# A change to a kernel

A Trainium2 kernel in raw Bass. Each change is traced through the code before it is run; then its result is given, and at the end why.

## The inputs

From the reference program:

~~~python
kernel_name = 'mk_decoder_postln_d1_seqx_r2_6d5044'
~~~

The reference program's inputs, by name, type and shape:

~~~text
x: float32 [8, 512, 512]
ctx_1024: float32 [8, 512, 512]
mask_BxS2_bk0: bool [8, 512]
L0_attn_qkv_w: float32 [512, 1536]
L0_attn_qkv_b: float32 [1536]
L0_attn_out_w: float32 [512, 512]
L0_attn_out_b: float32 [512]
L0_attn_norm1_w: float32 [512]
L0_attn_norm2_w: float32 [512]
L0_attn_mlp_w1: float32 [512, 2048]
L0_attn_mlp_b1: float32 [2048]
L0_attn_mlp_w2: float32 [2048, 512]
L0_attn_mlp_b2: float32 [512]
L0_xattn_ln_x_g: float32 [512]
L0_xattn_ln_x_b: float32 [512]
L0_xattn_ln_l_g: float32 [512]
L0_xattn_ln_l_b: float32 [512]
L0_xattn_q_gamma: float32 [64]
L0_xattn_k_gamma: float32 [64]
L0_xattn_W_q: float32 [512, 512]
L0_xattn_W_kv: float32 [512, 1024]
L0_xattn_W_out: float32 [512, 512]
L0_xattn_b_out: float32 [512]
L0_ffn_w_int8: int32 [512, 512]
L0_ffn_weight_scale: float32 []
L0_ffn_bias: float32 [512]
~~~

## The kernel

This version passes the check below. Parts that the changes do not touch are left out, as marked.

~~~python
from contextlib import ExitStack
import concourse.bass as bass
from concourse import mybir
F32 = mybir.dt.float32
F32R = mybir.dt.float32r
BF16 = mybir.dt.bfloat16
I32 = mybir.dt.int32
ACT = mybir.ActivationFunctionType
ALU = mybir.AluOpType
AX = mybir.AxisListType.X
P = 128
B, L, E = 8, 512, 512
TT = L // P
FT = E // P
H1, D1 = 16, 32
CH = P // D1
NC = H1 // CH
FF = 4 * E
GT = FF // P
H2, D2 = 8, 64
KV = 2 * L
KT = KV // P
SC = L + (L - P) + (L - 2 * P) + (L - 3 * P)
ROUND = 1.5 * 2 ** 23
def plan_banks(fills, before):
    per_turn = fills_of([bank for _, bank in fills])
    at, seen = {}, [0] * 8
    for name, bank in fills:
        at[name] = (bank, seen[bank])
        seen[bank] += 1
    def bank_of(name):
        return at[name][0]
    def count(name, i):
        bank, n = at[name]
        return before[bank] + i * per_turn[bank] + n + 1
    def count_first(bank, i):
        return before[bank] + i * per_turn[bank] + 1
    after = [before[k] + B * per_turn[k] for k in range(8)]
    return bank_of, count, count_first, after
def fills_of(banks):
    banks = list(banks)
    return [banks.count(k) for k in range(8)]
def plus(a, b):
    return [p + q for p, q in zip(a, b)]
def rows(dram, i):
    return dram[bass.ds(i * L, L), :].rearrange("(t p) e -> p t e", p=P)
# ... lines 47 to 50 left out
def layer_norm(sb, sem, tag, tiles, eps=1e-5):
# ... lines 52 to 54 left out
    rstd = sb(f"{tag}_rstd", [P, tiles])
# ... lines 56 to 59 left out
    rstd_ready = sem(f"{tag}_rstd_ready")
    preset = sem(f"{tag}_exponent_set")
    def measure(dve, x, t, i):
        dve.bn_stats(stats[:, t, :], x).then_inc(stats_ready, 1)
    def aggregate(dve, i):
# ... lines 65 to 69 left out
        dve.tensor_scalar(var[:, :], mean_var[:, :, 1], eps, None, ALU.add).then_inc(var_ready, 1)
    def prepare(pool):
        pool.memset(minus_half[:, :], -0.5).then_inc(preset, 1)
        pool.wait_ge(preset, 1)
    def power(pool, i):
        pool.wait_ge(var_ready, i + 1)
        pool.tensor_tensor(rstd[:, :], var[:, :], minus_half[:, :], ALU.pow).then_inc(rstd_ready, 1)
    def apply(dve, out, x, t, i):
        if t == 0:
            dve.wait_ge(rstd_ready, i + 1)
        return dve.tensor_scalar(out, x, mean_var[:, t, 0:1], rstd[:, t:t + 1], ALU.subtract, ALU.mult)
    return {"measure": measure, "aggregate": aggregate, "prepare": prepare, "power": power, "apply": apply}
def three_products(pe, out, lhs, rhs, first, last):
    (lh, ll), (rh, rl) = lhs, rhs
    pe.matmul(out, ll, rh, start=first, stop=False)
    pe.matmul(out, lh, rl, start=False, stop=False)
    return pe.matmul(out, lh, rh, start=False, stop=last)
# ... lines 87 to 126 stand in the diff
        bank = [ctx.enter_context(nc.psum_tensor(f"a_bank{k}", [P, 512], F32)) for k in range(8)]
        w_qkv_h = sb("w_qkv_h", [P, FT, 3 * E], F32R)
        w_qkv_l = sb("w_qkv_l", [P, FT, 3 * E], F32R)
# ... lines 130 to 132 left out
        table = sb("table", [P, L])
        w_norm = sb("w_norm", [P, FT])
        b_qk = sb("b_qk", [P, 2 * FT])
        b_v = sb("b_v", [P, E])
        b_out = sb("b_out", [P, E])
        minus_half = sb("minus_half", [P, TT])
# ... lines 139 to 161 stand in the diff
        loaded = sem("a_constants_loaded")
        preset = sem("a_constants_set")
        w_loaded = [sem(f"a_weights_loaded{s}") for s in range(2)]
        w_rounded = sem("a_weights_high_ready")
        w_split = sem("a_weights_split")
        x_loaded = sem("a_x_loaded")
        r_loaded = sem("a_residual_loaded")
        ss_ready = sem("a_squares_summed")
        ms_ready = sem("a_mean_square_ready")
        rstd_ready = sem("a_rstd_ready")
        rb_ready = sem("a_residual_ready")
        xs_ready = sem("a_x_scaled")
        xh_ready = sem("a_xT_high_ready")
        qh_ready = sem("a_q_high_ready")
# ... lines 176 to 181 stand in the diff
        pl_ready = sem("a_p_low_ready")
        on_step = sem("a_normalization_step")
        ch_ready = sem("a_c_high_ready")
# ... lines 185 to 191 stand in the diff
        pieces = []
        for f in range(FT):
            for c in (slice(0, SW), slice(SW, 3 * E)):
                pieces.append((qkv_w[f * P:(f + 1) * P, c], w_qkv_h[:, f, c], w_qkv_l[:, f, c]))
        for f in range(0, FT, SW // E):
            src = out_w[f * P:(f + SW // E) * P, :].rearrange("(k p) n -> p k n", p=P)
            pieces.append((src, w_out_h[:, f:f + SW // E, :], w_out_l[:, f:f + SW // E, :]))
        def staged(s, like):
            if len(like.shape) == 2:
                return stage[:, s % 2, 0:like.shape[1]]
# ... lines 202 to 211 stand in the diff
            for dst, src in consts:
                sp.dma_start(dst, src, allow_slow_non_contiguous=True).then_inc(loaded, 16)
            for s, (src, hi, _) in enumerate(pieces):
                if s >= 2:
                    sp.wait_ge(w_split, s - 1)
# ... lines 217 to 245 stand in the diff
                pool.wait_ge(ms_ready, i + 1)
# ... lines 247 to 297 stand in the diff
            for s, (_, hi, _) in enumerate(pieces):
                act.wait_ge(w_loaded[s % 2], 16 * (s // 2 + 1))
# ... lines 300 to 358 stand in the diff
            for k in range(8):
                dve.sem_inc(free[k], 1)
# ... lines 361 to 370 stand in the diff
                                         in1=xT_h[:, f, :].bitcast(F32), op0=ALU.mult, op1=ALU.subtract).then_inc(free[b], 1)
            def values(t, b, i, filled):
                dve.wait_ge(full[b], filled)
# ... lines 374 to 382 stand in the diff
                dve.wait_ge(w_rounded, s + 1)
# ... lines 384 to 438 stand in the diff
                        if m == 0:
                            dve.wait_ge(rb_ready, i * TT + TT)
                        dve.tensor_tensor(R[:, m, :], bank[bank_of(n)][:, :], R[:, m, :], ALU.add)\
                           .then_inc(free[bank_of(n)], 1)
        @block.tensor
        def _(pe):
            pe.wait_ge(loaded, 16 * len(consts))
            def turn_input(f, b, i, emptied):
                pe.wait_ge(free[b], emptied)
                pe.wait_ge(xs_ready, i * TT + TT)
                for t in range(TT):
                    ins = pe.transpose(bank[b][:, t * P:(t + 1) * P], X[:, t, f * P:(f + 1) * P], ident[:, :])
                ins.then_inc(full[b], 1)
            def project_values(t, b, emptied):
                pe.wait_ge(free[b], emptied)
                c, w = slice(t * P, (t + 1) * P), slice(2 * E, 3 * E)
                for f in range(FT):
# ... lines 456 to 461 stand in the diff
                pe.wait_ge(free[f], start[f] + 2)
# ... lines 463 to 506 stand in the diff
                        ins.then_inc(full[bank_of(n)], 1)
# ... lines 508 to 515 stand in the diff
                        if m == 0:
                            pe.wait_ge(c_ready, i * NC + NC)
                        c = slice(m * P, (m + 1) * P)
                        for f in range(FT):
                            ins = three_products(pe, bank[bank_of(n)][:, :], (cT_h[:, f, c], cT_l[:, f, c]),
                                                 (w_out_h[:, f, :], w_out_l[:, f, :]), f == 0, f == FT - 1)
                        ins.then_inc(full[bank_of(n)], 1)
    return after
def mlp_phase(nc, sem, banks, x, h_d, norm2_w, mlp_w1, mlp_b1, mlp_w2, mlp_b2, ident_d, x1_d):
    RING = 4
    LAG = 2
    SW = 1024
    fills = [(f"g{g}", 4 + g % 4) for g in range(GT)] + [(f"x{f}", 4 + f) for f in range(FT)]
    fills += [(f"y{t}", t) for t in range(TT)]
    full, free, start = banks
    bank_of, count, count_first, after = plan_banks(fills, plus(start, fills_of(4 + f for f in range(FT))))
    with ExitStack() as ctx:
        def sb(name, shape, dt=F32):
            return ctx.enter_context(nc.sbuf_tensor("m_" + name, shape, dt))
        bank = [ctx.enter_context(nc.psum_tensor(f"m_bank{k}", [P, 512], F32)) for k in range(8)]
# ... lines 536 to 545 left out
        R = sb("R", [P, TT, E])
        HS = sb("HS", [P, TT, E])
        squares = sb("squares", [P, E])
        ss = sb("ss", [P, TT])
        ms = sb("ms", [P, TT])
        rstd = sb("rstd", [P, TT])
        xT_h = sb("xT_h", [P, FT, L], F32R)
        xT_l = sb("xT_l", [P, FT, L], F32R)
# ... lines 554 to 559 left out
        norm = layer_norm(sb, sem, "m_norm", TT)
        loaded = sem("m_constants_loaded")
        preset = sem("m_exponent_set")
# ... lines 563 to 566 left out
        x_loaded = sem("m_x_loaded")
        ss_ready = sem("m_squares_summed")
        ms_ready = sem("m_mean_square_ready")
        rstd_ready = sem("m_rstd_ready")
# ... lines 571 to 581 left out
        for k in range(FT):
            for s in range(FF // SW):
                c = slice(s * SW, (s + 1) * SW)
                pieces.append((mlp_w1[k * P:(k + 1) * P, c], w1_h[:, k, c], w1_l[:, k, c]))
        for k in range(0, GT, SW // E):
            src = mlp_w2[k * P:(k + SW // E) * P, :].rearrange("(k p) n -> p k n", p=P)
            pieces.append((src, w2_h[:, k:k + SW // E, :], w2_l[:, k:k + SW // E, :]))
# ... lines 589 to 592 left out
        def _(sp):
# ... lines 594 to 596 left out
            sp.dma_start(H[:, :, :], rows(h_d, 0)).then_inc(h_loaded, 16)
            for s, (src, hi, _) in enumerate(pieces):
# ... lines 599 to 603 left out
            with sp.Fori(0, B) as i:
                sp.wait_ge(x1_stored, i * 16 + 1)
                sp.dma_start(R[:, :, :], rows(x, i)).then_inc(x_loaded, 16)
                sp.wait_ge(hs_ready, i * TT + TT)
                sp.wait_ge(rh_ready, i * TT + TT)
                sp.dma_start(H[:, :, :], rows(h_d, (i + 1) % B)).then_inc(h_loaded, 16)
                sp.wait_ge(x1_ready, i * TT + TT)
                sp.dma_start(rows(x1_d, i), R[:, :, :]).then_inc(x1_stored, 16)
# ... lines 612 to 614 left out
        def _(pool):
            pool.memset(minus_half[:, :], -0.5).then_inc(preset, 1)
            norm["prepare"](pool)
            pool.wait_ge(preset, 1)
            pool.wait_ge(loaded, 16 * 4)
            def invert(i):
                pool.wait_ge(ms_ready, i + 1)
                pool.tensor_tensor(rstd[:, :], ms[:, :], minus_half[:, :], ALU.pow).then_inc(rstd_ready, 1)
            def low(g, i):
                pool.wait_ge(gh_ready, i * GT + g + 1)
                pool.tensor_tensor(g_l[:, g % RING, :], g_f[:, g % RING, :], g_h[:, g % RING, :].bitcast(F32),
                                   ALU.subtract).then_inc(gl_ready, 1)
            invert(0)
            with pool.Fori(0, B) as i:
                for g in range(GT):
                    low(g, i)
                    if g == 3:
                        pool.wait_ge(x_loaded, i * 16 + 16)
                        for t in range(TT):
                            pool.tensor_tensor(R[:, t, :], R[:, t, :], H[:, t, :], ALU.add).then_inc(rh_ready, 1)
                    if g == 4:
                        pool.wait_ge(rh_ready, i * TT + TT)
                        for t in range(TT):
                            pool.tensor_tensor(R[:, t, :], R[:, t, :], b2[:, :], ALU.add).then_inc(rb_ready, 1)
                    if g == 10:
                        invert(i + 1)
                norm["power"](pool, i)
        @block.scalar
        def _(act):
            act.wait_ge(loaded, 16 * 4)
            def square(i):
                act.wait_ge(h_loaded, i * 16 + 16)
                for t in range(TT):
                    if t:
                        act.wait_ge(ss_ready, i * TT + t)
                    act.activation(squares[:, :], H[:, t, :], ACT.Square, accum_out=ss[:, t:t + 1]).then_inc(ss_ready, 1)
            def evacuate(f, bank_full, count, i):
                act.wait_ge(bank_full, count)
                act.activation(xT_h[:, f, :], bank[4 + f][:, :], ACT.Copy, scale=w_norm[:, f:f + 1]).then_inc(xh_ready, 1)
# ... lines 654 to 673 left out
        def _(dve):
# ... lines 675 to 678 left out
            def scale(i):
                dve.wait_ge(ss_ready, i * TT + TT)
                dve.tensor_scalar(ms[:, :], ss[:, :], 1.0 / E, 1e-6, ALU.mult, ALU.add).then_inc(ms_ready, 1)
                dve.wait_ge(rstd_ready, i + 1)
                for t in range(TT):
                    dve.tensor_scalar(HS[:, t, :], H[:, t, :], rstd[:, t:t + 1], None, ALU.mult).then_inc(hs_ready, 1)
# ... lines 685 to 716 left out
        def _(pe):
            pe.wait_ge(loaded, 16 * 4)
            def transposes(f, i, bank_free):
                pe.wait_ge(free[4 + f], bank_free)
                pe.wait_ge(hs_ready, i * TT + TT)
                for t in range(TT):
                    ins = pe.transpose(bank[4 + f][:, t * P:(t + 1) * P], HS[:, t, f * P:(f + 1) * P], ident[:, :])
# ... lines 724 to 727 left out
            with pe.Fori(0, B) as i:
                def up(g):
# ... lines 730 to 736 left out
                    for f in range(FT):
                        ins = three_products(pe, out[:, :], (w1_h[:, f, c], w1_l[:, f, c]), (xT_h[:, f, :], xT_l[:, f, :]),
                                             f == 0, f == FT - 1)
                    ins.then_inc(full[bank_of(n)], 1)
                def down(g):
                    pe.wait_ge(gl_ready, i * GT + g + 1)
                    for t in range(TT):
# ... lines 744 to 747 left out
                        ins = three_products(pe, bank[bank_of(n)][:, :], (g_h[:, g % RING, c], g_l[:, g % RING, c]),
# ... lines 749 to 763 left out
def projection_phase(nc, sem, banks, x1_d, ctx_d, a, ident_d, q_d, k_d, v_d):
    N = 3 * TT
# ... lines 766 to 768 left out
    fills = [(f"r{n}", n % 4) for n in range(N)] + [(f"v{n}", 4 + n % 4) for n in range(KT)]
    fills += turned + [(f"rT{j}", j % 8) for j in range(N)]
    full, free, start = banks
    bank_of, count, _, after = plan_banks(fills, plus(start, fills_of(range(8))))
    with ExitStack() as ctx:
        def sb(name, shape, dt=F32):
            return ctx.enter_context(nc.sbuf_tensor("p_" + name, shape, dt))
        bank = [ctx.enter_context(nc.psum_tensor(f"p_bank{k}", [P, 512], F32)) for k in range(8)]
# ... lines 777 to 785 left out
        XL = sb("XL", [P, TT, E])
        XC = sb("XC", [P, TT, E])
# ... lines 788 to 790 left out
        cT_h = sb("cT_h", [P, FT, L], F32R)
        cT_l = sb("cT_l", [P, FT, L], F32R)
        R = sb("R", [P, N, W])
        ssq = sb("ssq", [P, N, H2])
        rms = sb("rms", [P, N, H2])
        qT_h = sb("qT_h", [P, FT, L], F32R)
        qT_l = sb("qT_l", [P, FT, L], F32R)
        kT_h = sb("kT_h", [P, FT, KV], F32R)
        kT_l = sb("kT_l", [P, FT, KV], F32R)
        V = sb("V", [P, KT, H2, 2, D2], F32R)
# ... lines 801 to 803 left out
        norm = layer_norm(sb, sem, "p_norm", 2 * TT)
        loaded = sem("p_constants_loaded")
        preset = sem("p_exponent_set")
# ... lines 807 to 810 left out
        x_loaded = sem("p_x1_loaded")
# ... lines 812 to 820 left out
        vh_ready = sem("p_values_high_ready")
# ... lines 822 to 1050 left out
def cross_phase(nc, sem, banks, x1_d, mask_d, a, ident_d, q_d, k_d, v_d, out_d):
    RING = 4
# ... lines 1053 to 1064 left out
        order = [("s", 0, t) for t in range(TT)] if opening else []
# ... lines 1066 to 1078 left out
        fills, ring = [], 0
        for what, m, k in order:
# ... lines 1081 to 1086 left out
    full, free, start = banks
# ... lines 1088 to 1095 left out
        bank_of, count, _, _ = plan_banks(fills, before)
# ... lines 1097 to 1108 left out
    first = planned(order0, fills0, before0, 0)
    steady = planned(order1, fills1, before1, 1)
    final = planned(order2, fills2, before2, B)
    with ExitStack() as ctx:
        def sb(name, shape, dt=F32):
            return ctx.enter_context(nc.sbuf_tensor("c_" + name, shape, dt))
        ps = ctx.enter_context(nc.psum_tensor("c_ps", [P, 8, 512], F32))
        bank = [ps[:, k, :] for k in range(8)]
# ... lines 1117 to 1128 left out
        QS = sb("QS", [P, 2, 2, L], F32R)
        KS = sb("KS", [P, 2, KV], F32R)
        VS = sb("VS", [P, 2, KT, P], F32R)
        pr = sb("pr", [P, 2, TT, KV])
        pT_h = sb("pT_h", [P, RING, L], F32R)
        pT_l = sb("pT_l", [P, RING, L], F32R)
# ... lines 1135 to 1140 left out
        XN = sb("XN", [P, TT, E])
# ... lines 1142 to 1153 left out
        preset = sem("c_pool_constants_set")
# ... lines 1155 to 1166 left out
        ph_ready = sem("c_pT_high_ready")
# ... lines 1168 to 1178 left out
        xs_ready = sem("c_x2_scaled")
# ... lines 1180 to 1192 left out
        def head_count(i, h):
            return i * H2 + h
# ... lines 1195 to 1521 left out
        def sem(name):
            return ctx.enter_context(nc.semaphore(name))
# ... lines 1524 to 1530 left out
        full = [sem(f"bank_full{k}") for k in range(8)]
        free = [sem(f"bank_free{k}") for k in range(8)]
# ... lines 1533 to 1564 left out
~~~

## The check

Each version is built for the chip and then run in the instruction-level simulator with its race detector on. The run must end, and the outputs must be finite and agree with the reference within bounds. A version can fail by a data race, a semaphore race, a deadlock, NaN or inf, wrong values, a read of memory that it has not written, or a refusal by the build. The simulator fills memory that was never written with NaN and refuses most reads of bytes that still belong to an earlier tile.

## Change 1, to the kernel above

~~~diff
--- before.py
+++ after.py
@@ -87,40 +87,37 @@
 def attention_phase(nc, sem, banks, x, qkv_w, qkv_b, out_w, out_b, norm1_w, ident_d, table_d, h_d):
     SW = 1024
     KEYS = ((0,), (1, 3), (2,))
+    PIECES = len(KEYS)
     SIZES = [sum(L - m * P for m in keys) for keys in KEYS]
-    STARTS = [sum(SIZES[:j]) for j in range(len(KEYS))]
-    order = [("q", 0), ("k", 0)]
+    STARTS = [sum(SIZES[:j]) for j in range(PIECES)]
+    PARTS = 3
+    PAIR = 5 * D1
+    LOADS = 2 * PARTS * 16
+    STEPS = 4
+    order = []
     for h in range(H1):
-        if h // CH < NC - 1 and h % CH in (1, 2):
-            order.append(("kq"[h % CH - 1], h // CH + 1))
         order.append(("s", h))
-        if h:
-            order.append(("o", h - 1))
-        if H1 - 1 > h >= H1 - 1 - FT:
-            order.append(("x", h - (H1 - 1 - FT)))
-    order += [("v", 0), ("v", 1), ("o", H1 - 1), ("v", 2), ("v", 3)] + [("y", t) for t in range(TT)]
-    follow = [("q", 0), ("k", 0)]
-    for h in range(H1):
-        if h // CH < NC - 1 and h % CH in (1, 2):
-            follow.append(("kq"[h % CH - 1], h // CH + 1))
-        if h % CH == 1 and h > CH:
-            follow.append(("n", h // CH - 1))
-        follow.append(("s", h))
-        if h:
-            follow.append(("o", h - 1))
-        if H1 - 1 > h >= H1 - 1 - FT:
-            follow.append(("x", h - (H1 - 1 - FT)))
-    follow += [("v", 0), ("v", 1), ("o", H1 - 1), ("n", NC - 1), ("v", 2), ("v", 3)] + [("y", t) for t in range(TT)]
+        if h >= 2:
+            order.append(("o", h - 2))
+        if h < H1 - CH and h % CH < 2:
+            order.append(("kq"[h % CH], h // CH + 1))
+        if 10 <= h < 10 + FT:
+            order.append(("x", h - 10))
+        if h >= H1 - 2:
+            order.append(("kq"[h - (H1 - 2)], NC))
+    order += [("v", 0), ("o", H1 - 2), ("o", H1 - 1)] + [("v", t) for t in range(1, TT)] + [("y", t) for t in range(TT)]
     fills, ring = [], 0
     for what, m in order:
         if what == "s":
-            for j in range(len(KEYS)):
+            for j in range(PIECES):
                 fills.append((f"s{m}.{j}", ring % 5))
                 ring += 1
         else:
-            fills.append((f"{what}{m}", {"q": 7, "k": 7, "o": 5 + m % 2, "x": 7, "v": (3, 4, 5, 7)[m % 4], "y": m % 4}[what]))
+            fills.append((f"{what}{m}", {"q": 7, "k": 7, "o": 5 + m % 2, "x": 7, "v": (3, 4, 0, 1)[m % 4], "y": (2, 3, 4, 7)[m % 4]}[what]))
+    opening = [(f"x{f}", f) for f in range(FT)] + [(f"v{t}", (4, 5, 6, 0)[t]) for t in range(TT)] + [("k0", 7), ("q0", 7)]
     full, free, start = banks
-    bank_of, count, _, after = plan_banks(fills, plus(start, fills_of(range(8))))
+    bank_pre, count_pre, _, _ = plan_banks(opening, start)
+    bank_of, count, _, after = plan_banks(fills, plus(start, fills_of(b for _, b in opening)))
     with ExitStack() as ctx:
         def sb(name, shape, dt=F32):
             return ctx.enter_context(nc.sbuf_tensor("a_" + name, shape, dt))
@@ -139,23 +136,23 @@
         norm_eps = sb("norm_eps", [P, 1])
         X = sb("X", [P, TT, E])
         R = sb("R", [P, TT, E])
-        squares = sb("squares", [P, E])
+        squares = sb("squares", [P, E], BF16)
         ss = sb("ss", [P, TT])
         ms = sb("ms", [P, TT])
         rstd = sb("rstd", [P, TT])
         xT_h = sb("xT_h", [P, FT, L], F32R)
         xT_l = sb("xT_l", [P, FT, L], F32R)
         whole = sb("whole", [P, 2, L])
-        qT_h = sb("qT_h", [P, 2, L], F32R)
-        qT_l = sb("qT_l", [P, 2, L], F32R)
-        kz_h = sb("kz_h", [P, CH, L], F32R)
-        kz_l = sb("kz_l", [P, CH, L], F32R)
-        V_all = sb("V", [P, TT, H1 * 3 * D1 + D1], F32R)
-        V = V_all[:, :, 0:H1 * 3 * D1].rearrange("p t (h d) -> p t h d", h=H1)
-        pT = sb("pT", [P, SC])
+        q_h, q_l, k_h, k_l = (sb(n, [P, L], F32R) for n in ("q_h", "q_l", "k_h", "k_l"))
+        QS = sb("QS", [P, CH, L], F32R)
+        KS = sb("KS", [P, CH, L], F32R)
+        V_all = sb("V", [P, TT, H1 // 2 * PAIR + D1], F32R)
+        V = V_all[:, :, 0:H1 // 2 * PAIR].rearrange("p t (r b d) -> p t r b d", b=5, d=D1)
+        pT = sb("pT", [P, 2, SC])
         pT_h = sb("pT_h", [P, 2, SC], F32R)
         pT_l = sb("pT_l", [P, 2, SC], F32R)
         o_parts = [sb(f"o_part{k}", [P, L]) for k in range(3)]
+        c_f = sb("c_f", [P, L])
         cT_h = sb("cT_h", [P, FT, L], F32R)
         cT_l = sb("cT_l", [P, FT, L], F32R)
         stage = R[:, :, :].rearrange("p t e -> p (t e)").rearrange("p (s n) -> p s n", s=2)
@@ -176,6 +173,7 @@
         ql_ready = sem("a_q_low_ready")
         kh_ready = sem("a_k_high_ready")
         kl_ready = sem("a_k_low_ready")
+        stacked = [sem(f"a_stacks_loaded{k}") for k in range(CH)]
         vh_ready = sem("a_v_high_ready")
         vl_ready = sem("a_v_low_ready")
         ph_ready = sem("a_p_high_ready")
@@ -185,7 +183,7 @@
         c_ready = sem("a_c_chunk_ready")
         h_stored = sem("a_h_stored")
         block = ctx.enter_context(nc.Block())
-        PRESET = 2 + 2 * CH + 2 * TT
+        PRESET = 2 + 2 * TT
         consts = ((ident[:, :], ident_d), (table[:, :], table_d),
                   (w_norm[:, :], per_partition(norm1_w)), (b_qk[:, :], per_partition(qkv_b[0:2 * E])),
                   (b_v[:, :], on_all_partitions(qkv_b[2 * E:3 * E])), (b_out[:, :], on_all_partitions(out_b)))
@@ -202,10 +200,19 @@
             return stage[:, s % 2, :].rearrange("p (k n) -> p k n", n=E)
         def head_rows(h):
             return slice((h % CH) * D1, (h % CH + 1) * D1)
-        def piece(j):
-            return slice(STARTS[j], STARTS[j] + SIZES[j])
-        def pieces_done(i, h, j):
-            return (i * H1 + h) * len(KEYS) + j + 1
+        def out_rows(h):
+            first = D1 * (h % 2)
+            return [slice(first, first + D1), slice(first + D1, first + 2 * D1), slice(2 * D1 * (1 - h % 2), 2 * D1 * (1 - h % 2) + D1)]
+        def by_head(a):
+            return a.rearrange("p (r b d) -> p r b d", b=2, d=D1)
+        def v_high(t):
+            return V[:, t, :, 0:4:3, :]
+        def v_low(t):
+            return V[:, t, :, 1:5:3, :]
+        def last_piece(h):
+            return f"s{h}.{PIECES - 1}"
+        def head_count(i, h):
+            return i * H1 + h
         @block.sync
         def _(sp):
             sp.dma_start(X[:, :, :], rows(x, 0)).then_inc(x_loaded, 16)
@@ -217,29 +224,46 @@
                 sp.dma_start(staged(s, hi), src).then_inc(w_loaded[s % 2], 16)
             sp.wait_ge(w_split, len(pieces))
             sp.sem_inc(h_stored, 1)
+            def stack(h):
+                r, k = head_rows(h), h % CH
+                for s, (q, kk) in enumerate(((q_h, k_h), (q_h, k_l), (q_l, k_h))):
+                    to = slice(s * D1, (s + 1) * D1)
+                    sp.dma_start(QS[to, k, :].bitcast(F32), q[r, :].bitcast(F32)).then_inc(stacked[k], 16)
+                    sp.dma_start(KS[to, k, :].bitcast(F32), kk[r, :].bitcast(F32)).then_inc(stacked[k], 16)
             sp.wait_ge(full[FT - 1], start[FT - 1] + 1)
             sp.dma_start(X[:, :, :], rows(x, 1)).then_inc(x_loaded, 16)
+            sp.wait_ge(kl_ready, 1)
+            sp.wait_ge(ql_ready, 1)
+            for h in range(CH):
+                stack(h)
             with sp.Fori(0, B) as i:
                 sp.wait_ge(h_stored, i * 16 + 1)
                 sp.dma_start(R[:, :, :], rows(x, i)).then_inc(r_loaded, 16)
-                n = f"x{FT - 1}"
-                sp.wait_ge(full[bank_of(n)], count(n, i))
-                sp.dma_start(X[:, :, :], rows(x, (i + 2) % B)).then_inc(x_loaded, 16)
+                for c in range(1, NC + 1):
+                    if c == NC:
+                        n = f"x{FT - 1}"
+                        sp.wait_ge(full[bank_of(n)], count(n, i))
+                        sp.dma_start(X[:, :, :], rows(x, (i + 2) % B)).then_inc(x_loaded, 16)
+                    sp.wait_ge(kl_ready, i * NC + c + 1)
+                    sp.wait_ge(ql_ready, i * NC + c + 1)
+                    for k in range(CH):
+                        n = last_piece((c - 1) * CH + k)
+                        sp.wait_ge(full[bank_of(n)], count(n, i))
+                        stack(k)
                 n = f"y{TT - 1}"
                 sp.wait_ge(free[bank_of(n)], count(n, i) + 1)
                 sp.dma_start(rows(h_d, i), R[:, :, :]).then_inc(h_stored, 16)
             sp.wait_ge(h_stored, 16 * B + 1)
             sp.wait_ge(x_loaded, 16 * (B + 2))
+            for k in range(CH):
+                sp.wait_ge(stacked[k], LOADS * (B * NC + 1))
         @block.gpsimd
         def _(pool):
             pool.memset(minus_half[:, :], -0.5).then_inc(preset, 1)
             pool.memset(norm_eps[:, :], 1e-6).then_inc(preset, 1)
-            for k in range(CH):
-                for kz in (kz_h, kz_l):
-                    pool.memset(kz[:, k, :].bitcast(F32), 0.0).then_inc(preset, 1)
             for t in range(TT):
-                pool.memset(V[:, t, :, 2 * D1:3 * D1].bitcast(F32), 1.0).then_inc(preset, 1)
-                pool.memset(V_all[:, t, H1 * 3 * D1:H1 * 3 * D1 + D1].bitcast(F32), 1.0).then_inc(preset, 1)
+                pool.memset(V[:, t, :, 2, :].bitcast(F32), 1.0).then_inc(preset, 1)
+                pool.memset(V_all[:, t, H1 // 2 * PAIR:H1 // 2 * PAIR + D1].bitcast(F32), 1.0).then_inc(preset, 1)
             pool.wait_ge(preset, PRESET)
             pool.wait_ge(loaded, 16 * len(consts))
             def invert(i):
@@ -247,51 +271,70 @@
                 pool.tensor_tensor(rstd[:, :], ms[:, :], minus_half[:, :], ALU.pow).then_inc(rstd_ready, 1)
             def value_low(t, i):
                 pool.wait_ge(vh_ready, i * TT + t + 1)
-                pool.tensor_tensor(V[:, t, :, D1:2 * D1], whole[:, t % 2, :].rearrange("p (h d) -> p h d", h=H1),
-                                   V[:, t, :, 0:D1].bitcast(F32), ALU.subtract).then_inc(vl_ready, 1)
+                pool.tensor_tensor(v_low(t), by_head(whole[:, t % 2, :]), v_high(t).bitcast(F32), ALU.subtract)\
+                    .then_inc(vl_ready, 1)
+            def key_low(filled):
+                pool.wait_ge(free[7], filled + 1)
+                pool.tensor_tensor(k_l[:, :], whole[:, 1, :], k_h[:, :].bitcast(F32), ALU.subtract).then_inc(kl_ready, 1)
+            def query_low(filled):
+                pool.wait_ge(free[7], filled + 1)
+                pool.tensor_tensor(q_l[:, :], whole[:, 0, :], q_h[:, :].bitcast(F32), ALU.subtract).then_inc(ql_ready, 1)
             invert(0)
             for t in range(TT):
                 value_low(t, 0)
+            key_low(count_pre("k0", 0))
+            query_low(count_pre("q0", 0))
             with pool.Fori(0, B) as i:
-                for what, m in follow:
-                    if what == "q":
-                        pool.wait_ge(qh_ready, i * NC + m + 1)
-                        pool.tensor_tensor(qT_l[:, m % 2, :], whole[:, 0, :], qT_h[:, m % 2, :].bitcast(F32), ALU.subtract)\
-                            .then_inc(ql_ready, 1)
+                for what, m in order:
+                    n = f"{what}{m}"
+                    if what == "k":
+                        key_low(count(n, i))
+                    elif what == "q":
+                        query_low(count(n, i))
                     elif what == "s":
-                        for j in range(len(KEYS)):
-                            pool.wait_ge(ph_ready, pieces_done(i, m, j))
-                            pool.tensor_tensor(pT_l[:, m % 2, piece(j)], pT[:, piece(j)], pT_h[:, m % 2, piece(j)].bitcast(F32),
-                                               ALU.subtract).then_inc(pl_ready, 1)
-                        if m == 5:
+                        pool.wait_ge(ph_ready, head_count(i, m) + 1)
+                        pool.tensor_tensor(pT_l[:, m % 2, :], pT[:, m % 2, :], pT_h[:, m % 2, :].bitcast(F32),
+                                           ALU.subtract).then_inc(pl_ready, 1)
+                        if m == 7:
                             invert(i + 1)
-                        if TT <= m < 2 * TT:
-                            t = m - TT
+                        if m % CH == CH - 1 and m >= 2 * CH - 1:
+                            c = m // CH - 1
+                            pool.wait_ge(ch_ready, i * NC + c + 1)
+                            pool.tensor_tensor(cT_l[:, c, :], c_f[:, :], cT_h[:, c, :].bitcast(F32), ALU.subtract)\
+                                .then_inc(c_ready, 1)
+                        if 2 <= m < 2 + TT:
+                            t = m - 2
                             if t == 0:
                                 pool.wait_ge(r_loaded, i * 16 + 16)
                             pool.tensor_tensor(R[:, t, :], R[:, t, :], b_out[:, :], ALU.add).then_inc(rb_ready, 1)
-                    elif what == "n":
-                        pool.wait_ge(ch_ready, i * NC + m + 1)
-                        pool.tensor_tensor(cT_l[:, m, :], o_parts[0][:, :], cT_h[:, m, :].bitcast(F32), ALU.subtract)\
-                            .then_inc(c_ready, 1)
                     elif what == "v":
                         value_low(m, i + 1)
+                        if m == 1:
+                            pool.wait_ge(ch_ready, i * NC + NC)
+                            pool.tensor_tensor(cT_l[:, NC - 1, :], c_f[:, :], cT_h[:, NC - 1, :].bitcast(F32), ALU.subtract)\
+                                .then_inc(c_ready, 1)
         @block.scalar
         def _(act):
-            def square(i):
-                act.wait_ge(x_loaded, i * 16 + 16)
-                for t in range(TT):
-                    if t:
-                        act.wait_ge(ss_ready, i * TT + t)
-                    act.activation(squares[:, :], X[:, t, :], ACT.Square, accum_out=ss[:, t:t + 1]).then_inc(ss_ready, 1)
+            def square(t, i):
+                if t == 0:
+                    act.wait_ge(x_loaded, i * 16 + 16)
+                else:
+                    act.wait_ge(ss_ready, i * TT + t)
+                act.activation(squares[:, :], X[:, t, :], ACT.Square, accum_out=ss[:, t:t + 1]).then_inc(ss_ready, 1)
             def input_high(f, b, filled):
                 act.wait_ge(full[b], filled)
                 act.activation(xT_h[:, f, :], bank[b][:, :], ACT.Copy, scale=w_norm[:, f:f + 1]).then_inc(xh_ready, 1)
             def value_high(t, b, filled):
                 act.wait_ge(free[b], filled + 1)
-                act.activation(V[:, t, :, 0:D1], whole[:, t % 2, :].rearrange("p (h d) -> p h d", h=H1), ACT.Copy)\
-                   .then_inc(vh_ready, 1)
-            square(0)
+                act.activation(v_high(t), by_head(whole[:, t % 2, :]), ACT.Copy).then_inc(vh_ready, 1)
+            def key_high(c, filled):
+                act.wait_ge(full[7], filled)
+                act.activation(k_h[:, :], bank[7][:, :], ACT.Relu, bias=b_qk[:, NC + c % NC:NC + c % NC + 1]).then_inc(kh_ready, 1)
+            def query_high(c, filled):
+                act.wait_ge(full[7], filled)
+                act.activation(q_h[:, :], bank[7][:, :], ACT.Relu, bias=b_qk[:, c % NC:c % NC + 1]).then_inc(qh_ready, 1)
+            for t in range(TT):
+                square(t, 0)
             act.wait_ge(loaded, 16 * len(consts))
             for f in range(FT):
                 input_high(f, f, start[f] + 1)
@@ -300,59 +343,47 @@
                 act.activation(hi, staged(s, hi), ACT.Copy).then_inc(w_rounded, 1)
             act.wait_ge(preset, PRESET)
             for t in range(TT):
-                value_high(t, 4 + t, start[4 + t] + 1)
+                value_high(t, bank_pre(f"v{t}"), count_pre(f"v{t}", 0))
+            key_high(0, count_pre("k0", 0))
+            query_high(0, count_pre("q0", 0))
             with act.Fori(0, B) as i:
-                def keys_high(h):
-                    q = head_rows(h)
-                    act.activation(kz_h[q, h % CH, :], whole[q, 1, :], ACT.Copy).then_inc(kh_ready, 1)
-                for what, m in follow:
+                def evacuate(m):
+                    n = f"o{m}"
+                    act.wait_ge(full[bank_of(n)], count(n, i))
+                    if m % CH == 0 and m:
+                        act.wait_ge(on_step, (i * NC + m // CH) * STEPS)
+                    b, q = bank[bank_of(n)], head_rows(m)
+                    top, low, norm = out_rows(m)
+                    act.activation(o_parts[0][q, :], b[top, :], ACT.Copy)
+                    act.activation(o_parts[1][q, :], b[low, :], ACT.Copy)
+                    act.activation(o_parts[2][q, :], b[norm, :], ACT.Identity, bias=norm_eps[q, :]).then_inc(free[bank_of(n)], 1)
+                for what, m in order:
                     n = f"{what}{m}"
-                    if what in ("q", "k"):
-                        col = m + (NC if what == "k" else 0)
-                        act.wait_ge(full[7], count(n, i))
-                        if m == 0:
-                            act.wait_ge(vl_ready, (i + 1) * TT)
-                        elif what == "q":
-                            act.wait_ge(ql_ready, i * NC + m)
+                    if what in ("k", "q"):
+                        for k in range(CH):
+                            act.wait_ge(stacked[k], LOADS * (i * NC + m))
+                        if what == "k":
+                            key_high(m, count(n, i))
                         else:
-                            act.wait_ge(kl_ready, i * H1 + m * CH)
-                        act.activation(whole[:, "qk".index(what), :], bank[7][:, :], ACT.Relu, bias=b_qk[:, col:col + 1])\
-                           .then_inc(free[7], 1)
-                        act.wait_ge(free[7], count(n, i) + 1)
-                        if what == "q":
-                            act.activation(qT_h[:, m % 2, :], whole[:, 0, :], ACT.Copy).then_inc(qh_ready, 1)
-                        elif m == 0:
-                            for h in range(CH):
-                                keys_high(h)
+                            query_high(m, count(n, i))
                     elif what == "s":
+                        s = last_piece(m)
+                        act.wait_ge(free[bank_of(s)], count(s, i) + 1)
                         if m >= 2:
                             o = f"o{m - 2}"
                             act.wait_ge(full[bank_of(o)], count(o, i))
-                        for j in range(len(KEYS)):
-                            s = f"s{m}.{j}"
-                            act.wait_ge(free[bank_of(s)], count(s, i) + 1)
-                            act.activation(pT_h[:, m % 2, piece(j)], pT[:, piece(j)], ACT.Copy).then_inc(ph_ready, 1)
-                        c, k = m // CH, m % CH
-                        if c + 1 < NC and k >= 2:
-                            for h in (0, 1) if k == 2 else (2, 3):
-                                keys_high((c + 1) * CH + h)
-                        if m == 3:
-                            square(i + 1)
+                        act.activation(pT_h[:, m % 2, :], pT[:, m % 2, :], ACT.Copy).then_inc(ph_ready, 1)
+                        if 2 <= m < 2 + TT:
+                            square(m - 2, i + 1)
                     elif what == "o":
-                        act.wait_ge(full[bank_of(n)], count(n, i))
                         if m % CH == 0 and m:
-                            act.wait_ge(c_ready, i * NC + m // CH)
-                        b, q = bank[bank_of(n)], head_rows(m)
-                        for k in range(2):
-                            act.activation(o_parts[k][q, :], b[k * D1:(k + 1) * D1, :], ACT.Copy)
-                        act.activation(o_parts[2][q, :], b[2 * D1:3 * D1, :], ACT.Identity, bias=norm_eps[q, :])\
-                           .then_inc(free[bank_of(n)], 1)
-                        if m == H1 - 1:
-                            for t in range(2):
-                                value_high(t, bank_of(f"v{t}"), count(f"v{t}", i))
+                            continue
+                        if m % CH == 1 and m > 1:
+                            evacuate(m - 1)
+                        evacuate(m)
                     elif what == "x":
-                        input_high(m, bank_of(n), count(n, i))
-                    elif what == "v" and m >= 2:
+                        input_high(m, 7, count(n, i))
+                    elif what == "v":
                         value_high(m, bank_of(n), count(n, i))
         @block.vector
         def _(dve):
@@ -361,10 +392,10 @@
             def mean_square(i):
                 dve.wait_ge(ss_ready, i * TT + TT)
                 dve.tensor_scalar(ms[:, :], ss[:, :], 1.0 / E, 1e-6, ALU.mult, ALU.add).then_inc(ms_ready, 1)
-            def scale(i):
-                dve.wait_ge(rstd_ready, i + 1)
-                for t in range(TT):
-                    dve.tensor_scalar(X[:, t, :], X[:, t, :], rstd[:, t:t + 1], None, ALU.mult).then_inc(xs_ready, 1)
+            def scale(t, i):
+                if t == 0:
+                    dve.wait_ge(rstd_ready, i + 1)
+                dve.tensor_scalar(X[:, t, :], X[:, t, :], rstd[:, t:t + 1], None, ALU.mult).then_inc(xs_ready, 1)
             def input_low(f, b, i):
                 dve.wait_ge(xh_ready, i * FT + f + 1)
                 dve.scalar_tensor_tensor(out=xT_l[:, f, :], in0=bank[b][:, :], scalar=w_norm[:, f:f + 1],
@@ -374,9 +405,18 @@
                 if t >= 2:
                     dve.wait_ge(vl_ready, i * TT + t - 1)
                 dve.tensor_tensor(whole[:, t % 2, :], bank[b][:, :], b_v[:, :], ALU.add).then_inc(free[b], 1)
+            def key_whole(c, n):
+                dve.wait_ge(kh_ready, n)
+                dve.tensor_scalar(whole[:, 1, :], bank[7][:, :], b_qk[:, NC + c % NC:NC + c % NC + 1], 0.0, ALU.add, ALU.max)\
+                   .then_inc(free[7], 1)
+            def query_whole(c, n):
+                dve.wait_ge(qh_ready, n)
+                dve.tensor_scalar(whole[:, 0, :], bank[7][:, :], b_qk[:, c % NC:c % NC + 1], 0.0, ALU.add, ALU.max)\
+                   .then_inc(free[7], 1)
             dve.wait_ge(loaded, 16 * len(consts))
             mean_square(0)
-            scale(0)
+            for t in range(TT):
+                scale(t, 0)
             for f in range(FT):
                 input_low(f, f, 0)
             for s, (_, hi, lo) in enumerate(pieces):
@@ -384,55 +424,66 @@
                 dve.tensor_tensor(lo, staged(s, hi), hi.bitcast(F32), ALU.subtract).then_inc(w_split, 1)
             dve.wait_ge(preset, PRESET)
             for t in range(TT):
-                values(t, 4 + t, 0, start[4 + t] + 1)
+                values(t, bank_pre(f"v{t}"), 0, count_pre(f"v{t}", 0))
+            dve.wait_ge(vl_ready, TT)
+            key_whole(0, 1)
+            query_whole(0, 1)
             with dve.Fori(0, B) as i:
-                def keys_low(h):
-                    q = head_rows(h)
-                    dve.wait_ge(kh_ready, i * H1 + h + 1)
-                    dve.tensor_tensor(kz_l[q, h % CH, :], whole[q, 1, :], kz_h[q, h % CH, :].bitcast(F32), ALU.subtract)\
-                       .then_inc(kl_ready, 1)
-                for what, m in follow:
+                top, low, norm = (part[:, :] for part in o_parts)
+                HALF = L // 2
+                def divide_first(c):
+                    for o in (f"o{c * CH + CH - 1}", f"o{c * CH + CH - 2}"):
+                        dve.wait_ge(free[bank_of(o)], count(o, i) + 1)
+                    if c:
+                        dve.wait_ge(c_ready, i * NC + c)
+                    dve.tensor_tensor(c_f[:, :], top, low, ALU.add).then_inc(on_step, 1)
+                    dve.reciprocal(norm[:, 0:HALF], norm[:, 0:HALF]).then_inc(on_step, 1)
+                def divide_second(c):
+                    s = (i * NC + c) * STEPS
+                    dve.reciprocal(norm[:, HALF:L], norm[:, HALF:L]).then_inc(on_step, 1)
+                    dve.wait_ge(on_step, s + 3)
+                    dve.tensor_tensor(c_f[:, :], c_f[:, :], norm, ALU.mult).then_inc(on_step, 1)
+                    dve.wait_ge(on_step, s + 4)
+                    dve.tensor_copy(cT_h[:, c, :], c_f[:, :]).then_inc(ch_ready, 1)
+                for what, m in order:
                     n = f"{what}{m}"
-                    if what == "k" and m == 0:
-                        keys_low(0)
-                        keys_low(1)
+                    if what == "k":
+                        dve.wait_ge(kl_ready, i * NC + m)
+                        if m == NC:
+                            dve.wait_ge(vl_ready, (i + 1) * TT)
+                        key_whole(m, i * NC + m + 1)
+                    elif what == "q":
+                        dve.wait_ge(ql_ready, i * NC + m)
+                        query_whole(m, i * NC + m + 1)
                     elif what == "s":
                         for j, keys in enumerate(KEYS):
                             s = f"s{m}.{j}"
                             b, col, at = bank[bank_of(s)], 0, STARTS[j]
                             dve.wait_ge(full[bank_of(s)], count(s, i))
-                            if m:
-                                dve.wait_ge(pl_ready, pieces_done(i, m - 1, j))
+                            if j == 0 and m >= 2:
+                                dve.wait_ge(pl_ready, head_count(i, m) - 1)
                             for size in [L - k * P for k in keys]:
-                                ins = dve.tensor_tensor(pT[:, at:at + size], b[:, col:col + size], table[:, 0:size], ALU.mult)
+                                ins = dve.tensor_tensor(pT[:, m % 2, at:at + size], b[:, col:col + size], table[:, 0:size], ALU.mult)
                                 at, col = at + size, col + size
                             ins.then_inc(free[bank_of(s)], 1)
-                        c, k = m // CH, m % CH
-                        if m < 2:
-                            keys_low(m + 2)
-                        if c + 1 < NC and k >= 2:
-                            for h in (0, 1) if k == 2 else (2, 3):
-                                keys_low((c + 1) * CH + h)
-                        if m == 4:
+                        if m % CH == 2 and m > CH:
+                            divide_first(m // CH - 1)
+                        if m % CH == 3 and m > CH:
+                            divide_second(m // CH - 1)
+                        if m == 6:
                             mean_square(i + 1)
-                        if m == 7:
-                            scale(i + 1)
-                    elif what == "n":
-                        for o in (f"o{m * CH + CH - 1}", f"o{m * CH + CH - 2}"):
-                            dve.wait_ge(free[bank_of(o)], count(o, i) + 1)
-                        top, low, norm = (part[:, :] for part in o_parts)
-                        s = (i * NC + m) * 3
-                        dve.tensor_tensor(top, top, low, ALU.add).then_inc(on_step, 1)
-                        dve.reciprocal(norm, norm).then_inc(on_step, 1)
-                        dve.wait_ge(on_step, s + 2)
-                        dve.tensor_tensor(top, top, norm, ALU.mult).then_inc(on_step, 1)
-                        dve.wait_ge(on_step, s + 3)
-                        dve.tensor_copy(cT_h[:, m, :], top).then_inc(ch_ready, 1)
+                        if m in (8, 9):
+                            for t in range(2 * (m - 8), 2 * (m - 8) + 2):
+                                scale(t, i + 1)
+                    elif what == "o" and m == H1 - 1:
+                        divide_first(NC - 1)
+                        divide_second(NC - 1)
                     elif what == "x":
                         input_low(m, 7, i + 1)
                     elif what == "v":
                         if m == 0:
-                            dve.wait_ge(ql_ready, i * NC + NC)
+                            dve.wait_ge(ql_ready, i * NC + NC + 1)
+                            dve.wait_ge(kl_ready, i * NC + NC + 1)
                         values(m, bank_of(n), i + 1, count(n, i))
                     elif what == "y":
                         dve.wait_ge(full[bank_of(n)], count(n, i))
@@ -456,6 +507,14 @@
                     ins = three_products(pe, bank[b][:, :], (xT_h[:, f, c], xT_l[:, f, c]),
                                          (w_qkv_h[:, f, w], w_qkv_l[:, f, w]), f == 0, f == FT - 1)
                 ins.then_inc(full[b], 1)
+            def project_keys(which, c, emptied):
+                pe.wait_ge(free[7], emptied)
+                first = "qk".index(which) * E + c % NC * P
+                col = slice(first, first + P)
+                for f in range(FT):
+                    ins = three_products(pe, bank[7][:, :], (w_qkv_h[:, f, col], w_qkv_l[:, f, col]),
+                                         (xT_h[:, f, :], xT_l[:, f, :]), f == 0, f == FT - 1)
+                ins.then_inc(full[7], 1)
             for f in range(FT):
                 turn_input(f, f, 0, start[f] + 1)
             for f in range(FT):
@@ -463,44 +522,40 @@
             pe.wait_ge(w_split, len(pieces))
             pe.wait_ge(preset, PRESET)
             for t in range(TT):
-                project_values(t, 4 + t, start[4 + t] + 1)
+                project_values(t, bank_pre(f"v{t}"), count_pre(f"v{t}", 0))
+            project_keys("k", 0, count_pre("k0", 0))
+            project_keys("q", 0, count_pre("q0", 0))
             with pe.Fori(0, B) as i:
                 for what, m in order:
                     n = f"{what}{m}"
                     if what in ("q", "k"):
-                        pe.wait_ge(free[7], count(n, i))
-                        col = slice("qk".index(what) * E + m * P, "qk".index(what) * E + (m + 1) * P)
-                        for f in range(FT):
-                            ins = three_products(pe, bank[7][:, :], (w_qkv_h[:, f, col], w_qkv_l[:, f, col]),
-                                                 (xT_h[:, f, :], xT_l[:, f, :]), f == 0, f == FT - 1)
-                        ins.then_inc(full[7], 1)
+                        if m == NC and what == "k":
+                            pe.wait_ge(free[7], count(f"x{FT - 1}", i) + 1)
+                        project_keys(what, m, count(n, i))
                     elif what == "s":
-                        if m % CH == 0:
-                            pe.wait_ge(ql_ready, i * NC + m // CH + 1)
-                        pe.wait_ge(kl_ready, i * H1 + m + 1)
-                        c = (m // CH) % 2
+                        pe.wait_ge(stacked[m % CH], LOADS * (i * NC + m // CH + 1))
                         for j, keys in enumerate(KEYS):
                             s = f"s{m}.{j}"
                             pe.wait_ge(free[bank_of(s)], count(s, i))
                             col = 0
                             for t in keys:
-                                size, k, q = L - t * P, slice(t * P, (t + 1) * P), slice(t * P, L)
-                                ins = three_products(pe, bank[bank_of(s)][:, col:col + size],
-                                                     (kz_h[:, m % CH, k], kz_l[:, m % CH, k]),
-                                                     (qT_h[:, c, q], qT_l[:, c, q]), True, True)
+                                size = L - t * P
+                                ins = pe.matmul(bank[bank_of(s)][:, col:col + size], KS[0:PARTS * D1, m % CH, t * P:(t + 1) * P],
+                                                QS[0:PARTS * D1, m % CH, t * P:L], start=True, stop=True)
                                 col += size
                             ins.then_inc(full[bank_of(s)], 1)
                     elif what == "o":
                         b = bank[bank_of(n)]
                         pe.wait_ge(free[bank_of(n)], count(n, i))
-                        pe.wait_ge(pl_ready, pieces_done(i, m, len(KEYS) - 1))
+                        pe.wait_ge(pl_ready, head_count(i, m) + 1)
                         if m == 0:
                             pe.wait_ge(vl_ready, (i + 1) * TT)
+                        first = m // 2 * PAIR + m % 2 * 2 * D1
                         for part in (pT_l, pT_h):
                             at = 0
                             for t in [t for keys in KEYS for t in keys]:
                                 size = L - t * P
-                                ins = pe.matmul(b[:, t * P:L], V_all[:, t, m * 3 * D1:m * 3 * D1 + P], part[:, m % 2, at:at + size],
+                                ins = pe.matmul(b[:, t * P:L], V_all[:, t, first:first + P], part[:, m % 2, at:at + size],
                                                 start=part is pT_l and at == 0, stop=part is pT_h and at + size == SC,
                                                 skip_group_check=True)
                                 at += size
@@ -508,8 +563,6 @@
                     elif what == "x":
                         turn_input(m, 7, i + 1, count(n, i))
                     elif what == "v":
-                        if m == 0:
-                            pe.wait_ge(free[7], count(f"x{FT - 1}", i) + 1)
                         project_values(m, bank_of(n), count(n, i))
                     elif what == "y":
                         pe.wait_ge(free[bank_of(n)], count(n, i))
~~~

### Trace

1. The diff, in order.
- Plan: `order` rewritten, `follow` dropped. Bank 7 serves k/q/x and y3; v uses 3,4,0,1; y uses 2,3,4,7. The new `opening` covers preamble banks.
- Buffers: `squares` BF16; `q_h,q_l,k_h,k_l`, `QS`, `KS`, paired `V`, double `pT`, new `c_f`.
- Semaphores: `stacked[4]`; `PRESET` is 10.
- Sync: six DMAs per head stack.
- Pool: `key_low`, `query_low`, value lows, whole-head p lows, c lows from `c_f`.
- Scalar: `key_high`/`query_high` from PSUM, deferred `evacuate`, squares spread out.
- Vector: `key_whole`/`query_whole`, split division, scale in halves.
- Tensor: one K=96 matmul per key tile; the V window is shifted.

2. Does it fit in SBUF? Bytes per partition: w_qkv 49152, w_out 16384, table and biases 6144, ident 512, X and R 16384, squares 1024, xT 16384, whole 4096, q/k 8192, QS and KS 16384, V 1312·4·4=20992, pT 10240, pT_h/l 20480, o_parts 6144, c_f 2048, cT 16384. The sum is 210944, plus about 116 for the small tiles, 211060. The Trainium skill's SBUF page gives 224−16, about 208 KiB usable, about 212,800. It fits by roughly 1.7 KB.

3. Is the V window right? A pair has five blocks: high even, low even, ones, high odd, low odd. `v_high` takes blocks 0 and 3, `v_low` 1 and 4. An even head starts at block 0: rows 0:32 high, 32:64 low, 64:96 ones. An odd head starts at block 2: rows 0:32 ones, 32:64 high, 64:96 low. `out_rows` gives the same slices. Head 15: first = 7·160+64 = 1184, end 1312, exactly the width, and the tail is memset. Memsets total 2+2·4=10=`PRESET`. Closed.

4. Do the stacks give the old product? Parts are (q_h,k_h), (q_h,k_l), (q_l,k_h) on partitions 0:96; the matmul reads `0:PARTS * D1` = 0:96, all written. Per stack each `stacked[k]` gains 6·16=96=`LOADS`. PE for head 0, i=0 waits 96; head 4 waits 192; head 0, i=1 waits 480 = 96·5, after preamble plus c=1..4. The next stack for k waits for `full` of the previous head's last piece, so increments of two stacks cannot mix under one wait. The scalar engine waits `LOADS * (i * NC + m)` on all four before rewriting k_h; those DMAs also follow kl and ql, so the low tiles are covered by the chain. Closed.

5. Are pT, pT_h and pT_l safe? The vector engine at head m waits `pl_ready` for head m−2, whose pool read follows ACT's. ACT waits `full` of o(m−2) before pT_h; pool waits `ph_ready` after that. At m=0 of the next trip, the vector engine passed `divide_first(3)`, which waits for evacuated o14 and o15, hence pl of head 15. Closed.

6. Can the deferred evacuation deadlock? o4 is evacuated at ACT's o5, after s7, once `on_step` reaches 4. The vector engine emits divide_first(0) at s6 (needing o2 and o3, evacuated after s4 and s5) and divide_second(0) at s7 (two more, s+3 and s+4 matching). PE's o6, which needs bank 5, comes after s8; ACT has freed it by then. No cycle. `c_f` for c=1 waits `c_ready` 1, emitted by pool at s7. For c=0 of the next trip, the y fills waited `c_ready` NC. Closed.

7. Banks at the tail: s15 uses 0,1,2 and s14 uses 2,3,4; v0..v3 take 3,4,0,1 with `free` counts from the plan, y takes 2,3,4,7. Bank 7 for k4 additionally waits for x3. Each fill waits on the vector engine's or ACT's release. Closed.

8. `whole` has two slots shared by values and by keys (slot 1) and queries (slot 0). Inside the tail: `values(0)` waits ql and kl at i·4+5, so k4 and q4 lows are done. `values(2)` and `values(3)` wait `vl_ready` at (i+1)·4+1 and +2, so the lows of t=0 and t=1 are done. In the preamble, `dve.wait_ge(vl_ready, TT)` stands before key_whole(0).

9. Across the loop edge: what orders `value_low(3, i + 1)` on pool, reading whole[:, 1], before the next trip's `key_whole(1, ...)`, writing it? With i=0 ended and i=1 begun, the vector engine does s0 and then k1. At k1 it waits `kl_ready` ≥ 1·4+1=5. That fifth increment is pool's k4 low, issued before pool's v0..v3. `if m == NC: dve.wait_ge(vl_ready, (i + 1) * TT)` stands only at k4, where in trip 1 it asks for 8; k1 has no such wait. The removed ACT line had guarded the first q/k of each trip (`if m == 0`).

10. Can the order come through another engine? `key_whole` waits `kh_ready` 6: ACT's k1 follows ACT's own value_high(3), which orders only ACT's read. ACT waits for `full[7]` and `stacked` ≥ 96·5; those stacks follow kl and ql number 5, again before the value lows. PE reaches k1 after y and s0; its waits on pool work in the tail are `pl_ready` at o14 and o15, for p lows that pool makes before its v steps, and `c_ready` NC, emitted inside pool's v1 step before value_low(2) and (3); its `vl_ready` wait at o0 lies after s2. The vector engine's y step waits `rb_ready`, incremented at pool's s2..s5. Its s0 has no `pl_ready` wait, and m=0 waits only for `full`. In the loop sync waits for kl, ql, full, free and its own `h_stored`, none past pool's v1. No path remains.

11. The same holds for slot 0: `value_low(2, i + 1)` reads whole[:, 0], while `query_whole(1, ...)` in the next trip waits only `ql_ready` ≥ 5 and `qh_ready` ≥ 6. Vector and pool are separate streams, joined only by semaphores as the skill's architecture overview states.

12. Weighing: space, stacks, layout, division and bank order close. The open place is a cross-engine read against a write of `whole` at each trip edge, with no ordering chain. Four projections' worth of PE time between them may make the values right in practice, but a detector of unordered accesses should name it at the second trip. The forecast is a data race on `whole`.

Verdict before the run: it fails with a data race (chance of passing: 8 in 100).

### Result

The version failed with a data race.

~~~text
RaceCondition: Single-core race (core 0)
WRITE(a_V) without proper synchronization with prior op READ(a_V) which is PE instruction #393, but this WRITE is only synchronized with PE instructions through #388.
Prior Instruction I-1910 :  PE Matmult out=[dt.float32@a_bank5_set:[[512, 128], [1, 512]]] in=[dt.float32r@a_pT_h_set:[[2560, 128], [1, 512]], dt.float32r@a_V_set+1120:[[5248, 128], [1, 128]]] start_tensor_calc=False stop_tensor_calc=False tile_size=(128, 128) tile_position=(0, 0) 
Current Instruction I-815 : ACT Activation wait:S[bank_free3]>=R[Activation_tmp_790] out=[dt.float32r@a_V_set:[[5248, 128], [160, 8], [96, 2], [1, 32]]] in=[dt.float32@a_whole_set:[[1024, 128], [1, 512]], 0, 1, 0] func=ActivationFunctionType.Copy  update:S[a_v_high_ready]++1
~~~

## Trying a fix

ACT I-815 waits `bank_free3`, so it is `value_high` for v0, rewriting V tile 0. PE I-1910 reads `a_V` from 1120 = 7·160 into bank 5: head 14, tile 0. The new `order` puts v0 before o14 and o15. ACT's new branch runs `value_high(0)` at v0, where `free[3]` covers only the projection, so sync ends at PE #388, before #393. The old code wrote tile 0 after o15 had filled. The repair must put this write after both old readers; a wait for o15's fill covers o14 by PE order, and pool's low write follows `vh_ready`. Separately, steps 9 to 11 hold: k1 and q1 can overwrite `whole` before value lows 3 and 2. Waiting for `vl_ready` at k1 covers both and k4.

~~~diff
--- before.py
+++ after.py
@@ -385,4 +385,7 @@
                         input_high(m, 7, count(n, i))
                     elif what == "v":
+                        if m == 0:
+                            o = f"o{H1 - 1}"
+                            act.wait_ge(full[bank_of(o)], count(o, i))
                         value_high(m, bank_of(n), count(n, i))
         @block.vector
@@ -450,5 +453,5 @@
                     if what == "k":
                         dve.wait_ge(kl_ready, i * NC + m)
-                        if m == NC:
+                        if m == 1:
                             dve.wait_ge(vl_ready, (i + 1) * TT)
                         key_whole(m, i * NC + m + 1)
~~~

PE's o15 needs p low 15 and the release of o13, both served by ACT work before v0, so the new wait closes no cycle. At k1 of trip i, `vl_ready` reaches (i + 1)·4 from work of the previous trip or the preamble, so that count is reachable. No space or semaphore total changes. Left is a hidden second fault in the long tail or in the stack transfers; the recount of these found none. Chance of passing: 84 in 100.

The patched version passed the check.

The run confirms that both hunks together build and pass; it was not run on a chip. The first cures the reported fault: ACT overwrites V tile 0 only after o15 has filled. It gives up that copy's overlap with PE's o14 and o15. Calling `value_high(0, ...)` after `evacuate(m)` at ACT's o15 would also do. The `m == 1` hunk rests on the code, since no run tested it alone.

## Why change 1 failed

The deciding rule, that an overwrite must wait for another engine's reads, comes from the message; the skill's overview calls unsynced access a real hazard. Before the change, `if m == H1 - 1` on ACT held the writes of tiles 0 and 1 back until the last head's output had been waited for and evacuated. On a chip, heads 14 and 15 could multiply with the next batch's values (not run).

The trace in hindsight. The outcome was reached by a wrong cause: the trace blamed `whole`, the message names `a_V`. Step 3 checked the V window and memsets but never asked who still reads V when `value_high(0, ...)` writes it. Step 12 is false: "The open place is a cross-engine read against a write of `whole`"; a second open place was V tile 0 against o14 and o15, and that one was reported.

The fault of steps 9 to 11 stands on the code: trip 1's k1 asked for `kl_ready` ≥ 5 and, in `key_whole`, for `kh_ready` ≥ 6, and neither count waits for pool's value lows 2 and 3. The failing run stopped on V and reported nothing of it. The patched version lacks it: `if m == 1:` puts the wait `vl_ready` ≥ 8 before trip 1's `key_whole(1, ...)`, and `query_whole(1, ...)` follows in DVE order. No run shows this fault by itself.

To carry over. When a change reorders one step list that several engines follow, check each engine's overwrite of a shared tile against every read of the old bytes by another engine, whether that read stands before or after the write in the list or in the previous trip. Do this for every buffer the step touches and not only its bank or staging slot.
